# Two transformer layers: context attention, routed attention experts, sign-weight feed-forward

A Trainium2 kernel in raw Bass, and a series of changes to it. Each change is traced through the code, then its result is given.

Each stage is one or more blocks of per-engine programs, and within a block the programs order one another only through counting semaphores. The expert stage walks `ROUNDS` over 32 pairs of expert and batch: the PE projects queries and keys, ACT, DVE and GpSimd split each result into three entries of `parts`, and SP moves those by DMA into `qs[m % 2]` and `ks[m % 2]`. `maxima` and `row_max` find the row maxima, which `move_max` adds as two more rows of `qs[m % 2]`, and then `attend`, `values`, `turn_out`, `turn_norm` and `add` finish the pair. Where `expert` is set, `value` turns each awaited count into an expression in the loop's expert. The sign stage loads byte weights, turns them into `w0`, `w1` and `w2`, and runs three matmul layers on activations split into three parts.

## The inputs

The reference program's inputs, by name, type and shape:

~~~text
x: float32 [4, 512, 256]
ctx_1024: float32 [4, 64, 256]
mask_BxS2_bf1: bool [4, 64]
L0_xattn_Wq: float32 [256, 256]
L0_xattn_Wkv: float32 [256, 512]
L0_xattn_Wout: float32 [256, 256]
L0_ffn_rW1: float32 [128, 256]
L0_ffn_rb1: float32 [128]
L0_ffn_ln_g: float32 [128]
L0_ffn_ln_b: float32 [128]
L0_ffn_rW2: float32 [8, 128]
L0_ffn_rb2: float32 [8]
L0_ffn_qW: float32 [8, 256, 256]
L0_ffn_qb: float32 [8, 256]
L0_ffn_kW: float32 [8, 256, 256]
L0_ffn_kb: float32 [8, 256]
L0_ffn_vW: float32 [8, 256, 256]
L0_ffn_vb: float32 [8, 256]
L0_ffn_oW: float32 [8, 256, 256]
L0_ffn_ob: float32 [8, 256]
L1_xattn_Wq: float32 [256, 256]
L1_xattn_Wk: float32 [256, 256]
L1_xattn_Wv: float32 [256, 256]
L1_xattn_Wo: float32 [256, 256]
L1_xattn_pre_g: float32 [256]
L1_xattn_pre_b: float32 [256]
L1_xattn_ln_g: float32 [256]
L1_xattn_ln_b: float32 [256]
L1_ffn_k0: bool [512, 1024]
L1_ffn_k1: bool [1024, 1024]
L1_ffn_k2: bool [1024, 256]
L1_ffn_s0: float32 []
L1_ffn_s1: float32 []
L1_ffn_s2: float32 []
~~~

## The kernel

This version passes the check below. Parts that the changes do not touch are left out, as marked.

~~~python
from contextlib import ExitStack
import numpy as np
import concourse.bass as bass
from concourse import mybir
F32 = mybir.dt.float32
BF16 = mybir.dt.bfloat16
U8 = mybir.dt.uint8
U32 = mybir.dt.uint32
ALU = mybir.AluOpType
ACT = mybir.ActivationFunctionType
AX = mybir.AxisListType
P = 128
B, S, D = 4, 512, 256
T = B * S // P
TB = S // P
KC = D // P
S2 = 64
NCTX = B * S2
H0, H1 = 16, 8
E, HE, DH = 8, 16, 16
R1 = D // 2
FF = 1024
OC = FF // P
EPS = 1e-5
LOWEST = -3.4028234663852886e38
HC = HE // KC
G4 = 4
RING = 6
Q_PARTS, K_PARTS = (0, 0, 0, 1, 1, 2), (0, 1, 2, 0, 1, 0)
SPLIT_ROWS = len(Q_PARTS) * DH
MAX_ROWS = SPLIT_ROWS + 2
# ... lines 32 to 35 left out
    return ap.broadcast_to(shape)
def by(ap, n):
    dims = " ".join("abcdef"[:len(ap.shape) - 1])
    return ap.rearrange(f"{dims} (g n) -> {dims} g n", n=n)
class Steps:
    def __init__(self, engine, semaphore):
        self.engine, self.semaphore, self.count = engine, semaphore, 0
    def did(self, instruction):
        instruction.then_inc(self.semaphore, 1)
        self.count += 1
    def wait(self):
        self.engine.wait_ge(self.semaphore, self.count)
CONST_WIDTHS = (("ident", P), ("heads16", H0 // KC), ("heads8", H1 // KC), ("first", E), ("eps", 1), ("one", 1))
CONST = {name: slice(sum(w for _, w in CONST_WIDTHS[:i]), sum(w for _, w in CONST_WIDTHS[:i + 1]))
         for i, (name, _) in enumerate(CONST_WIDTHS)}
NCONST = sum(w for _, w in CONST_WIDTHS)
class Scope:
    def __init__(self, nc, name, stack):
        self.nc, self.name, self.stack = nc, name, stack
    def sem(self, name):
        return self.stack.enter_context(self.nc.semaphore(f"{self.name}_{name}"))
    def sems(self, names):
        return [self.sem(n) for n in names.split()]
    def sb(self, name, shape, dt=F32):
        return self.stack.enter_context(self.nc.sbuf_tensor(f"{self.name}_{name}", shape, dt))
def context_stage(nc, t, io, name, more):
    with ExitStack() as stack:
        sc = Scope(nc, name, stack)
# ... lines 64 to 70 left out
        @block.sync
        def _(sp):
            for out, src in loads:
                sp.dma_start(out[:], src).then_inc(loaded, 16)
        @block.vector
        def _(dve):
            dve.wait_ge(loaded, 16 * len(loads))
            steps = Steps(dve, own)
            for i in range(NCTX // P):
                steps.did(nc.vector.bn_stats(t.stats[:, i, :], cx[:, i, :]))
            steps.did(nc.vector.tensor_scalar(t.bound[:], mask[:], 0.5, -LOWEST, ALU.subtract, ALU.mult))
            steps.wait()
            steps.did(nc.vector.tensor_scalar(t.bound[:], t.bound[:], 2.0, None, ALU.mult))
            for i in range(NCTX // P):
                last = nc.vector.bn_aggr(t.mv[:, i, :], t.stats[:, i, :])
            last.then_inc(var_ready, 1)
            dve.wait_ge(std_ready, 1)
            steps.did(nc.vector.reciprocal(t.rstd[:, 0:2], t.std[:, 0:2]))
            steps.wait()
            for i in range(NCTX // P):
                last = nc.vector.tensor_scalar(cn[:, i, :], cx[:, i, :], t.mv[:, i, 0:1], t.rstd[:, i:i + 1],
                                               ALU.subtract, ALU.mult)
            last.then_inc(normed, 1)
        @block.scalar
        def _(act):
            act.wait_ge(var_ready, 1)
            nc.scalar.activation(t.std[:, 0:2], t.mv[:, 0:2, 1], ACT.Sqrt, bias=t.eps).then_inc(std_ready, 1)
            for c in range(KC):
                act.wait_ge(turned, c + 1)
                src = t.ps[:, c, 0:NCTX]
                nc.scalar.copy(t.ctxT[:, c, :], src)
                for a in range(2):
                    nc.scalar.copy(t.ctxT2[:, c, :, a, :], src.rearrange("p (b k) -> p b k", b=B))
            for c in range(KC):
                act.wait_ge(turned, KC + c + 1)
                nc.scalar.activation(t.ctxnT[:, c, :], t.ps[:, KC + c, 0:NCTX], ACT.Identity,
                                     bias=t.pre[:, 1, c:c + 1], scale=t.pre[:, 0, c:c + 1])
        @block.tensor
        def _(pe):
            pe.wait_ge(loaded, 16 * len(loads))
            for n, src in enumerate((cx, cn)):
                if n:
                    pe.wait_ge(normed, 1)
                for c in range(KC):
                    for i in range(NCTX // P):
                        last = nc.tensor.transpose(t.ps[:, n * KC + c, i * P:(i + 1) * P], src[:, i, c * P:(c + 1) * P],
                                                   t.ident)
                    last.then_inc(turned, 1)
def layernorm_stage(nc, t, name, affine=None, rounds=1):
    with ExitStack() as stack:
        sc = Scope(nc, name, stack)
# ... lines 122 to 126 left out
        def _(dve):
            steps = Steps(dve, own)
            for r in range(rounds):
                src = t.x if r == 0 else xn
                for b in range(B):
                    if r:
                        dve.wait_ge(xn_ready, b + 1)
                    for k in range(b * TB, (b + 1) * TB):
                        steps.did(nc.vector.bn_stats(t.stats[:, k, :], src[:, k, :]))
                    steps.wait()
                    for k in range(b * TB, (b + 1) * TB):
                        last = nc.vector.bn_aggr(t.mv[:, k, :], t.stats[:, k, :])
                    last.then_inc(var_ready, 1)
                for b in range(B):
                    dve.wait_ge(std_ready, r * B + b + 1)
                    steps.did(nc.vector.reciprocal(t.rstd[:, b * TB:(b + 1) * TB], t.std[:, b * TB:(b + 1) * TB]))
                    steps.wait()
                    for k in range(b * TB, (b + 1) * TB):
                        last = nc.vector.tensor_scalar(xn[:, k, :], src[:, k, :], t.mv[:, k, 0:1], t.rstd[:, k:k + 1],
                                                       ALU.subtract, ALU.mult)
                    last.then_inc(xn_ready, 1)
        @block.scalar
        def _(act):
            for j in range(rounds * B):
                b = j % B
                act.wait_ge(var_ready, j + 1)
                nc.scalar.activation(t.std[:, b * TB:(b + 1) * TB], t.mv[:, b * TB:(b + 1) * TB, 1], ACT.Sqrt,
                                     bias=t.eps).then_inc(std_ready, 1)
            for b in range(B):
                for c in range(KC):
                    act.wait_ge(turned, b * KC + c + 1)
                    out, bank = t.xnT[:, c, b * S:(b + 1) * S], t.ps[:, b * KC + c, :]
                    if affine is None:
                        nc.scalar.copy(out, bank)
                    else:
                        nc.scalar.activation(out, bank, ACT.Identity, bias=affine[1][:, c:c + 1],
                                             scale=affine[0][:, c:c + 1])
        @block.tensor
        def _(pe):
            for b in range(B):
                pe.wait_ge(xn_ready, (rounds - 1) * B + b + 1)
                for c in range(KC):
                    for i in range(TB):
                        last = nc.tensor.transpose(t.ps[:, b * KC + c, i * P:(i + 1) * P],
                                                   xn[:, b * TB + i, c * P:(c + 1) * P], t.ident)
                    last.then_inc(turned, 1)
def context_attention(nc, t, name, heads, weights, order, scale, rotary, keys_in, limit, rows):
    dh, hc = D // heads, heads // KC
    NK = heads * S2
    NC = NK // KC
    NB = NK // P
    sin_cos = ("cos", "sin") if rotary else ("cos",)
    with ExitStack() as outer:
        so = Scope(nc, name, outer)
        W = so.sb("w", [P, KC, len(order), D])
# ... lines 182 to 200 left out
            def _(sp):
                sp.dma_start(W[:], weights).then_inc(loaded, 16)
# ... lines 203 to 255 left out
                def _(pool):
                    for j, job in enumerate(jobs):
                        pool.wait_ge(taken, j + 1)
                        n = width(job)
                        nc.gpsimd.tensor_tensor(target(job), part[:, j % 2, 0, 0:n], part[:, j % 2, 1, 0:n], ALU.add)\
                            .then_inc(k_sum, 1)
            else:
                @block.scalar
                def _(act):
                    for j, job in enumerate(jobs):
                        act.wait_ge(made, j + 1)
                        nc.scalar.copy(target(job), t.ps[:, 2 * (j % 4), 0:width(job)]).then_inc(taken, 1)
        with ExitStack() as stack:
# ... lines 269 to 277 left out
            LAG = 2
# ... lines 279 to 343 left out
            def _(pool):
                for i in range(T):
                    pool.wait_ge(max_ready, i + 1)
                    pr = by(prob[:, i % 2, :], S2)
                    nc.gpsimd.tensor_tensor(pr, pr, bcast(mx[:, i % 2, :], 2, S2), ALU.subtract).then_inc(centred, 1)
            @block.scalar
            def _(act):
                for i in range(T + 1):
                    if i < T:
                        act.wait_ge(centred, i + 1)
                        nc.scalar.activation(prob[:, i % 2, :], prob[:, i % 2, :], ACT.Exp, scale=scale)\
                            .then_inc(exp_ready, 1)
                    if i >= 1:
                        j = i - 1
                        act.wait_ge(p_turned, j + 1)
                        if j >= 2:
                            act.wait_ge(o_ready, j - 1)
                        n = NB * P // 512
                        nc.scalar.copy(probT[:, j % 2, :].rearrange("p (a n) -> p a n", a=n), t.ps[:, 4:4 + n, :])\
                            .then_inc(p_evacuated, 1)
# ... lines 364 to 373 left out
            def _(sp):
                if rows is not None:
                    sp.dma_start(gb[:], rows).then_inc(rows_in, 16)
            @block.tensor
            def _(pe):
                for i in range(T + 1):
                    if i < T:
                        if rows is not None:
                            pe.wait_ge(normed, i + 1)
                        if i >= 2:
                            pe.wait_ge(evacuated, i - 1)
                        for c in range(KC):
                            last = nc.tensor.transpose(t.ps[:, i % 2, c * P:(c + 1) * P], o[:, i, c * P:(c + 1) * P], t.ident)
                        last.then_inc(turned, 1)
                    if i:
                        j = i - 1
                        pe.wait_ge(evacuated, j + 1)
                        if j >= 2:
                            pe.wait_ge(y_taken, j - 1)
                        for kc in range(KC):
                            last = nc.tensor.matmul(t.ps[:, 2 + j % 2, 0:D], oT[:, j % 2, kc * P:(kc + 1) * P],
                                                    w["o"][:, kc, :], start=kc == 0, stop=kc == KC - 1)
                        last.then_inc(y_ready, 1)
            @block.scalar
            def _(act):
                if rows is not None:
                    act.wait_ge(var_ready, 1)
                    nc.scalar.activation(t.std[:], t.mv[:, :, 1], ACT.Sqrt, bias=t.eps).then_inc(std_ready, 1)
                for i in range(T + 1):
                    if i < T:
                        act.wait_ge(turned, i + 1)
                        if i >= 2:
                            act.wait_ge(y_ready, i - 1)
                        nc.scalar.copy(oT[:, i % 2, :], t.ps[:, i % 2, 0:KC * P]).then_inc(evacuated, 1)
                    if i and rows is not None:
                        j = i - 1
                        act.wait_ge(y_ready, j + 1)
                        if j >= 2:
                            act.wait_ge(y_taken, j - 1)
                        nc.scalar.activation(gl[:, j % 2, :], t.ps[:, 2 + j % 2, 0:D], ACT.Gelu).then_inc(gelu_ready, 1)
# ... lines 414 to 447 left out
def router_stage(nc, t, io):
    with ExitStack() as stack:
# ... lines 450 to 469 left out
        def _(sp):
            for out, src in loads:
                sp.dma_start(out[:], src).then_inc(loaded, 16)
# ... lines 473 to 506 left out
        def _(act):
            for b in range(B):
                act.wait_ge(var_ready, b + 1)
                nc.scalar.activation(t.std[:, b * TB:(b + 1) * TB], t.mv[:, b * TB:(b + 1) * TB, 1], ACT.Sqrt,
                                     bias=t.eps).then_inc(std_ready, 1)
            for b in range(B):
                act.wait_ge(turned, b + 1)
                nc.scalar.activation(hT[:, b * S:(b + 1) * S], t.ps[:, b, :], ACT.Relu, bias=cols[:, 1:2],
                                     scale=cols[:, 0:1]).then_inc(relu_ready, 1)
            act.wait_ge(logits_in, 1)
            nc.scalar.activation(pr[:], lg[:], ACT.Exp).then_inc(exp_ready, 1)
            for b in range(B):
                act.wait_ge(gt_turned, b + 1)
                nc.scalar.copy(gT[:, b * S:(b + 1) * S], t.ps[0:E, b, :]).then_inc(gt_ready, 1)
        @block.vector
        def _(dve):
# ... lines 523 to 569 left out
            for k in range(T):
                dve.wait_ge(centred, k + 1)
                nc.vector.tensor_tensor(t.x[:, k, :], t.x[:, k, :],
                                        t.ps[:, 4 + k % 4, 0:D], ALU.add).then_inc(bias_ready, 1)
PAIRS = E * B
def round_steps(n):
# ... lines 576 to 607 left out
ROUNDS = range(-2, PAIRS + 1)
MISC = ("turn_out", "row_max", "turn_norm", "project", "add", "project_v")
MISC_LIST = [s for n in ROUNDS for s in round_steps(n) if s[0] in MISC]
MISC_AT = {step: i for i, step in enumerate(MISC_LIST)}
# ... lines 612 to 620 left out
class Rounds:
    def __init__(self, engine, nc, steps):
        self.engine, self.expert = engine, None
        self.n = 0
# ... lines 625 to 632 left out
    def walk(self, steps):
# ... lines 634 to 640 left out
        if end:
            end(self, self.n)
    def value(self, count, *args):
        m, rest = args[0], args[1:]
        v = count(m, *rest)
        if self.expert is None:
            return v
        step = count(m + B, *rest) - v
        assert v > 0 and step >= 0 and count(m + 2 * B, *rest) - v == 2 * step
        return self.expert * step + (v - step) if step else v
    def wait(self, semaphore, count, *args):
        v = self.value(count, *args)
        if self.expert is not None or v > 0:
            self.engine.wait_ge(semaphore, v)
    def wait_both(self, first, second):
        for semaphore, v in [(w[0], self.snapped(self.value(*w[1:]))) for w in (first, second)]:
            if self.expert is not None or v > 0:
                self.engine.wait_ge(semaphore, v)
    def snapped(self, value):
        return value if isinstance(value, int) else self.engine.snap(value)
    def expert_of(self, m):
        return m // B if self.expert is None else self.expert + (m // B - 1)
def expert_stage(nc, t, io):
    with ExitStack() as stack:
        sc = Scope(nc, "experts", stack)
        wqk_in, wv_in, wo_in = sc.sems("wqk_in wv_in wo_in")
        qk_moved, max_moved = sc.sems("qk_moved0 qk_moved1"), sc.sems("max_moved0 max_moved1")
        max_scores, maxed, scores, exped, summed, out_taken = sc.sems("max_scores maxed scores exped summed out_taken")
        misc_made, added, high_ready, rest_ready, mid_ready, low_ready, max_high, max_split, inverse, normed, \
            gate_ready, ones_ready, v_taken, turned_taken, sum_clear = sc.sems(
                "misc_made added high_ready rest_ready mid_ready low_ready max_high max_split inverse normed "
                "gate_ready ones_ready v_taken turned_taken sum_clear")
        QW = 4 * KC * P + 4
        VW = KC * D + D
# ... lines 675 to 690 left out
        MX = t.ps[:, 0:4, :]
        EX = t.ps[:, 4:6, :]
        OUT = t.ps[:, 6, :]
        SH = t.ps[:, 7, :]
# ... lines 695 to 703 left out
        freed = {"turn_out": (normed, sum_count), "row_max": (max_split, row_count), "turn_norm": (turned_taken, row_count),
                 "project": (rest_ready, project_count), "project_v": (v_taken, value_count), "add": (added, value_count)}
        block = stack.enter_context(nc.Block())
        @block.sync
        def _(sp):
            def load_qk(e):
                sp.dma_start(wqk[:], io["e_qk"][e]).then_inc(wqk_in, 16)
            def load_v(e):
                sp.dma_start(wv[:], io["e_v"][e]).then_inc(wv_in, 16)
            def load_o(e):
                sp.dma_start(wo[:], io["e_o"][e]).then_inc(wo_in, 16)
            def move_split(r, m, c):
                r.wait_both((low_ready, project_count, m, 2 * c + 1),
                            (scores, score_count, m - 2, HC * (c + 1) - 1, TB - 1))
                for a, (dst, order) in enumerate(((qs[m % 2], Q_PARTS), (ks[m % 2], K_PARTS))):
                    for g, part in enumerate(order):
                        sp.dma_start(dst[g * DH:(g + 1) * DH, c * HC:(c + 1) * HC, :], parts[:, 2 * c + a, part, :])\
                            .then_inc(qk_moved[c], 16)
            def move_max(r, m, c):
                r.wait_both((max_split, row_count, m, c), (scores, score_count, m - 2, HC * (c + 1) - 1, TB - 1))
                for a in range(2):
                    sp.dma_start(qs[m % 2][SPLIT_ROWS + a:SPLIT_ROWS + a + 1, c * HC:(c + 1) * HC, :], nm[:, c, a, :])\
                        .then_inc(max_moved[c], 16)
            def start(r, n):
                if 0 <= n + 1 < PAIRS:
                    move_split(r, n + 1, 1)
            def step(r, m, a):
                move_max(r, m, a)
            def projected(r, m, a):
                if a == 1:
                    move_split(r, m, 0)
            def end(r, n):
                for m, semaphore, count, last, load in ((n + 2, rest_ready, project_count, 3, load_qk),
                                                        (n + 1, v_taken, value_count, 1, load_v),
                                                        (n - 1, misc_made, lambda m, a: misc_count(m, "add", a), 1, load_o)):
                    if m % B == B - 1 and B - 1 <= m < PAIRS - 1:
                        r.wait(semaphore, count, m, last)
                        if r.expert is not None:
                            sp.wait_ge(semaphore, 1)
                        load(r.expert_of(m + 1))
            load_qk(0)
            load_v(0)
            load_o(0)
            Rounds(sp, nc, {"start": start, "row_max": step, "project": projected, "end": end})
        @block.tensor
        def _(pe):
            def shared(r, kind, m, a):
                at = MISC_AT[kind, m, a]
                if at:
                    kind, m, a = MISC_LIST[at - 1]
                    r.wait(*freed[kind], m, a)
            def maxima(r, m, a):
                h, half = divmod(a, 2)
                if h % HC == 0 and half == 0:
                    r.wait(qk_moved[h // HC], moved_count, m)
                r.wait(maxed, lambda m: max_count(m, h, half) - 2, m)
                for q in range(2 * half, 2 * half + 2):
                    last = nc.tensor.matmul(MX[:, q, :], qs[m % 2][0:SPLIT_ROWS, h, q * P:(q + 1) * P],
                                            ks[m % 2][0:SPLIT_ROWS, h, :], start=True, stop=True)
                last.then_inc(max_scores, 1)
            def attend(r, m, a):
                h, half = divmod(a, 2)
                if h % HC == 0 and half == 0:
                    r.wait(max_moved[h // HC], max_moved_count, m)
                if m == 0 and a == 0:
                    pe.wait_ge(ones_ready, 4)
                for k in (2 * half, 2 * half + 1):
                    r.wait(exped, lambda m: score_count(m, h, k) - 2, m)
                    nc.tensor.matmul(EX[:, k % 2, :], ks[m % 2][:, h, k * P:(k + 1) * P], qs[m % 2][:, h, :],
                                     start=True, stop=True).then_inc(scores, 1)
            def values(r, m, a):
                g, k = divmod(a, TB)
                if k == 0:
                    r.wait(exped, score_count, m, G4 * g + G4 - 1, TB - 1)
                    r.wait(out_taken, lambda m: sum_count(m, g) - 1, m)
                if m == 0 and a == 0:
                    pe.wait_ge(sum_clear, 1)
                if a == 0:
                    r.wait(v_taken, value_count, m, 1)
                for j in range(G4):
                    h = G4 * g + j
# ... lines 785 to 788 left out
            def turn_out(r, m, g):
                shared(r, "turn_out", m, g)
                r.wait(out_taken, sum_count, m, g)
                for q in range(TB):
                    last = nc.tensor.transpose(SH[:, q * P:(q + 1) * P], out_sb[:, g % 2, q * P:(q + 1) * P], t.ident)
                last.then_inc(misc_made, 1)
            def row_max(r, m, c):
                shared(r, "row_max", m, c)
                r.wait(maxed, max_count, m, HC * (c + 1) - 1, 1)
                for q in range(TB):
                    last = nc.tensor.transpose(SH[0:HC, q * P:(q + 1) * P], nmx[:, q, c * HC:(c + 1) * HC], t.ident)
                last.then_inc(misc_made, 1)
            def turn_norm(r, m, c):
                shared(r, "turn_norm", m, c)
                r.wait(normed, lambda m: sum_count(m, 2 * c + 1), m)
                for q in range(TB):
                    last = nc.tensor.transpose(SH[:, q * P:(q + 1) * P], on[:, q, c * P:(c + 1) * P], t.ident)
                last.then_inc(misc_made, 1)
            def project(r, m, a):
                shared(r, "project", m, a)
                c, w = divmod(a, 2)
                if m % B == 0 and a == 0:
                    r.wait(wqk_in, lambda m: 16 * (m // B + 1), m)
                for kc in range(KC):
                    col = ((w * KC + c) * KC + kc) * P
                    last = nc.tensor.matmul(SH, wqk[:, col:col + P], t.xnT[:, kc, (m % B) * S:(m % B + 1) * S],
                                            start=kc == 0, stop=kc == KC - 1)
                last.then_inc(misc_made, 1)
            def project_v(r, m, half):
                shared(r, "project_v", m, half)
                if m % B == 0 and half == 0:
                    r.wait(wv_in, lambda m: 16 * (m // B + 1), m)
                for i in range(2):
                    tok = (m % B) * S + (2 * half + i) * P
                    for kc in range(KC):
                        last = nc.tensor.matmul(SH[:, i * D:(i + 1) * D], t.xnT[:, kc, tok:tok + P],
                                                wv[:, kc * D:(kc + 1) * D], start=kc == 0, stop=kc == KC - 1)
                last.then_inc(misc_made, 1)
            def add(r, m, half):
                shared(r, "add", m, half)
                if half == 0:
                    r.wait(turned_taken, row_count, m, KC - 1)
                    if m % B == 0:
                        r.wait(wo_in, lambda m: 16 * (m // B + 1), m)
                for i in range(2):
                    q = 2 * half + i
                    for kc in range(KC):
                        last = nc.tensor.matmul(SH[:, i * D:(i + 1) * D], onT[:, kc, q * P:(q + 1) * P],
                                                wo[:, kc * D:(kc + 1) * D], start=kc == 0, stop=kc == KC - 1)
                last.then_inc(misc_made, 1)
            Rounds(pe, nc, {"maxima": maxima, "attend": attend, "values": values, "turn_out": turn_out,
                            "row_max": row_max, "turn_norm": turn_norm, "project": project, "project_v": project_v,
                            "add": add})
        @block.scalar
        def _(act):
            def attend(r, m, a):
                h, half = divmod(a, 2)
                if half == 0:
                    r.wait(summed, lambda m: values_before(m, h), m)
                for k in (2 * half, 2 * half + 1):
                    r.wait(scores, score_count, m, h, k)
                    nc.scalar.activation(prob[:, ring_slot(m, h), k, :], EX[:, k % 2, :], ACT.Exp, scale=DH ** -0.5)\
                        .then_inc(exped, 1)
            def project(r, m, a):
                r.wait(misc_made, misc_count, m, "project", a)
                if m >= 1:
                    r.wait(qk_moved[a // 2], moved_count, m - 1)
                w = a % 2
                bias = wqk[:, 4 * KC * P + w * KC + a // 2:4 * KC * P + w * KC + a // 2 + 1]
                nc.scalar.activation(parts[:, a, 0, :], SH, ACT.Identity, bias=bias).then_inc(high_ready, 1)
            def values(r, m, a):
                g, k = divmod(a, TB)
                if k < TB - 1:
                    return
                r.wait(summed, sum_count, m, g)
                if m * HE // G4 + g >= 2:
                    pm, pg = divmod(m * (HE // G4) + g - 2, HE // G4)
                    r.wait(misc_made, lambda x: misc_count(x, "turn_out", pg), pm)
                nc.scalar.copy(out_sb[:, g % 2, :], OUT).then_inc(out_taken, 1)
            def turn_norm(r, m, c):
                r.wait(misc_made, misc_count, m, "turn_norm", c)
                nc.scalar.copy(onT[:, c, :], SH).then_inc(turned_taken, 1)
            Rounds(act, nc, {"attend": attend, "project": project, "values": values, "turn_norm": turn_norm})
        @block.vector
        def _(dve):
# ... lines 874 to 878 left out
            def project(r, m, a):
                r.wait(high_ready, project_count, m, a)
                k = 4 * m + a
                if k >= 2:
                    r.wait(low_ready, lambda m: project_count(m, a) - 2, m)
                w = a % 2
                bias = wqk[:, 4 * KC * P + w * KC + a // 2:4 * KC * P + w * KC + a // 2 + 1]
                nc.vector.scalar_tensor_tensor(rest[:, a % 2, :], SH, bias, parts[:, a, 0, :], ALU.add, ALU.subtract)\
                    .then_inc(rest_ready, 1)
            def project_v(r, m, half):
                r.wait(misc_made, misc_count, m, "project_v", half)
                if m >= 2:
                    r.wait(summed, sum_count, m - 2, HE // G4 - 1)
                for i in range(2):
                    last = nc.vector.tensor_tensor(vs[m % 2][:, 2 * half + i, :, 0:DH], by(SH[:, i * D:(i + 1) * D], DH),
                                                   by(wv[:, KC * D:VW], DH), ALU.add)
                last.then_inc(v_taken, 1)
            def row_max(r, m, c):
                r.wait(misc_made, misc_count, m, "row_max", c)
                if m >= 1:
                    r.wait(max_moved[c], max_moved_count, m - 1)
                nc.vector.tensor_copy(nm[:, c, 0, :], SH[0:HC, :]).then_inc(max_high, 1)
                r.wait(max_high, row_count, m, c)
                nc.vector.tensor_tensor(nm[:, c, 1, :], SH[0:HC, :], nm[:, c, 0, :], ALU.subtract).then_inc(max_split, 1)
            def turn_out(r, m, g):
                r.wait(misc_made, misc_count, m, "turn_out", g)
                heads = SH.rearrange("p (q j d) -> p q j d", q=TB, j=G4)
                nc.vector.reciprocal(rinv[:], heads[:, :, :, DH]).then_inc(inverse, 1)
                r.wait(inverse, sum_count, m, g)
                for q in range(TB):
                    last = nc.vector.tensor_tensor(by(on[:, q, g * G4 * DH:(g + 1) * G4 * DH], DH), heads[:, q, :, 0:DH],
                                                   bcast(rinv[:, q, :], 2, DH), ALU.mult)
                last.then_inc(normed, 1)
            def add(r, m, half):
                if half == 0:
                    nc.vector.tensor_copy(gate[:], t.gates[:, r.expert_of(m), (m % B) * TB:(m % B + 1) * TB])\
                        .then_inc(gate_ready, 1)
                r.wait(misc_made, misc_count, m, "add", half)
                r.wait(gate_ready, lambda m: m + 1, m)
                for i in range(2):
                    q = 2 * half + i
# ... lines 920 to 922 left out
            nc.vector.memset(OUT, 0.0).then_inc(sum_clear, 1)
            for i in range(2):
                nc.vector.memset(ks[i][SPLIT_ROWS:MAX_ROWS, :, :], 1.0).then_inc(ones_ready, 1)
                nc.vector.memset(vs[i][:, :, :, DH:DH + 1], 1.0).then_inc(ones_ready, 1)
            Rounds(dve, nc, {"maxima": maxima, "project": project, "project_v": project_v, "row_max": row_max,
                             "turn_out": turn_out, "add": add})
        @block.gpsimd
        def _(pool):
            def project(r, m, a):
                r.wait(rest_ready, project_count, m, a)
                if m >= 1:
                    r.wait(qk_moved[a // 2], moved_count, m - 1)
                nc.gpsimd.tensor_tensor(parts[:, a, 1, :], rest[:, a % 2, :], t.one.broadcast_to([P, S]), ALU.mult)\
                    .then_inc(mid_ready, 1)
                r.wait(mid_ready, project_count, m, a)
                nc.gpsimd.tensor_tensor(parts[:, a, 2, :], rest[:, a % 2, :], parts[:, a, 1, :], ALU.subtract)\
                    .then_inc(low_ready, 1)
            Rounds(pool, nc, {"project": project})
def sign_stage(nc, t, io):
    with ExitStack() as stack:
        sc = Scope(nc, "sign", stack)
        loaded, w_ready, x_high, x_rest, x_mid, x_low = sc.sems("loaded w_ready x_high x_rest x_mid x_low")
        made, kept, high, left, mid, low, y_ready, y_added, stored = sc.sems("made kept high left mid low y_ready y_added stored")
        words = [sc.sb(f"words{i}", [P, rows, width // 4], U32)
                 for i, (rows, width) in enumerate(((2 * KC, FF), (OC, FF), (OC, D)))]
        signs = [w[:].bitcast(U8) for w in words]
        w0 = sc.sb("w0", [P, KC, FF], BF16)
        w1 = sc.sb("w1", [P, OC, FF], BF16)
        w2 = sc.sb("w2", [P, OC, D], BF16)
        sv = sc.sb("sv", [P, 3])
        sv4 = sc.sb("sv4", [P, 3])
        xp = sc.sb("xp", [P, 2, 3, KC, S], BF16)
        xr = sc.sb("xr", [P, 2, KC * S])
        hp = [sc.sb(f"hp{i}", [P, 3, OC, S], BF16) for i in range(2)]
        hf = sc.sb("hf", [P, 2, S])
        hr = sc.sb("hr", [P, 2, S])
        loads = list(zip(words, (io["k0"], io["k1"], io["k2"]))) + [(sv, io["sv"])]
        block = stack.enter_context(nc.Block())
        @block.sync
        def _(sp):
            for out, src in loads:
                sp.dma_start(out[:], src).then_inc(loaded, 16)
            for b in range(B):
                sp.wait_ge(y_added, (b + 1) * TB)
                sp.dma_start(io["out"][:, b * TB:(b + 1) * TB, :], t.x[:, b * TB:(b + 1) * TB, :]).then_inc(stored, 16)
            sp.wait_ge(stored, 16 * B)
        @block.gpsimd
        def _(pool):
            for b in range(B):
                xv = xr[:, b % 2, :].rearrange("p (c s) -> p c s", c=KC)
                if b >= 2:
                    pool.wait_ge(made, (2 * (b - 2) + 1) * OC)
                pool.wait_ge(x_rest, b + 1)
                nc.gpsimd.tensor_copy(xp[:, b % 2, 1, :, :], xv).then_inc(x_mid, 1)
                pool.wait_ge(x_mid, b + 1)
                nc.gpsimd.tensor_tensor(xp[:, b % 2, 2, :, :], xv, xp[:, b % 2, 1, :, :], ALU.subtract).then_inc(x_low, 1)
        @block.tensor
        def _(pe):
            pe.wait_ge(w_ready, 3)
            for b in range(B):
                for layer, (w, src, n) in enumerate(((w0, xp[:, b % 2, :, :, :], KC), (w1, hp[0], OC))):
                    if layer == 0:
                        pe.wait_ge(x_low, b + 1)
                    else:
                        pe.wait_ge(low, (2 * b + 1) * OC)
                    for c in range(OC):
                        u = (2 * b + layer) * OC + c
# ... lines 990 to 995 left out
                        last.then_inc(made, 1)
                pe.wait_ge(low, (2 * b + 2) * OC)
                for i in range(TB):
                    j = b * TB + i
# ... lines 1000 to 1007 left out
        def _(act):
            act.wait_ge(w_ready, 3)
            def x_parts(b):
                if b >= 2:
                    act.wait_ge(made, (2 * (b - 2) + 1) * OC)
                nc.scalar.copy(xp[:, b % 2, 0, :, :], t.xnT[:, :, b * S:(b + 1) * S]).then_inc(x_high, 1)
            x_parts(0)
            for b in range(B):
                for layer in range(2):
                    if layer == 0 and b + 1 < B:
                        x_parts(b + 1)
                    for c in range(OC):
# ... lines 1020 to 1024 left out
                            .then_inc(kept, 1)
                        act.wait_ge(kept, u + 1)
                        if c == 0 and b:
                            if layer == 0:
                                act.wait_ge(made, 2 * b * OC)
                            else:
                                act.wait_ge(y_ready, b * TB)
                        nc.scalar.copy(hp[layer][:, 0, c, :], hf[:, u % 2, :]).then_inc(high, 1)
        @block.vector
        def _(dve):
            dve.wait_ge(loaded, 16 * len(loads))
            nc.vector.tensor_tensor(w0[:], signs[0][:, 0:KC, :], signs[0][:, KC:2 * KC, :], ALU.subtract)
            nc.vector.tensor_scalar(w1[:], signs[1], 2.0, -1.0, ALU.mult, ALU.add).then_inc(w_ready, 1)
            nc.vector.tensor_scalar(w2[:], signs[2], 2.0, -1.0, ALU.mult, ALU.add).then_inc(w_ready, 1)
            nc.vector.tensor_scalar(sv4[:, 0:1], sv[:, 0:1], 4.0, None, ALU.mult)
            nc.vector.tensor_scalar(sv4[:, 1:2], sv[:, 1:2], 2.0, None, ALU.mult).then_inc(w_ready, 1)
            def x_parts(b):
                xv = xr[:, b % 2, :].rearrange("p (c s) -> p c s", c=KC)
                dve.wait_ge(x_high, b + 1)
                if b >= 2:
                    dve.wait_ge(x_low, b - 1)
                nc.vector.tensor_tensor(xv, t.xnT[:, :, b * S:(b + 1) * S], xp[:, b % 2, 0, :, :], ALU.subtract)\
                    .then_inc(x_rest, 1)
            x_parts(0)
            for b in range(B):
                for layer in range(2):
# ... lines 1051 to 1062 left out
                for i in range(TB):
                    j = b * TB + i
                    dve.wait_ge(y_ready, j + 1)
                    nc.vector.scalar_tensor_tensor(t.x[:, j, :], t.ps[:, 4 + j % 4, 0:D], sv[:, 2:3], t.x[:, j, :],
                                                   ALU.mult, ALU.add).then_inc(y_added, 1)
class State:
    pass
STAGES = 5
def build(nc, io):
    with ExitStack() as stack:
        sc = Scope(nc, "main", stack)
        t = State()
        t.ps = stack.enter_context(nc.psum_tensor("ps", [P, 8, 512], F32))
        t.const = sc.sb("const", [P, NCONST])
        t.x = sc.sb("x", [P, T, D])
        t.xnT = sc.sb("xnT", [P, KC, B * S])
        t.gates = sc.sb("gates", [P, E, T])
        t.stats = sc.sb("stats", [P, T, 6])
        t.mv = sc.sb("mv", [P, T, 2])
        t.std = sc.sb("std", [P, T])
        t.rstd = sc.sb("rstd", [P, T])
        t.ident = t.const[:, CONST["ident"]]
        t.eps = t.const[:, CONST["eps"]]
        t.one = t.const[:, CONST["one"]]
        t.heads = {16: t.const[:, CONST["heads16"]], 8: t.const[:, CONST["heads8"]]}
        for layer in range(2):
            with ExitStack() as inner:
                si = Scope(nc, f"context{layer}", inner)
                t.ctxT = si.sb("ctxT", [P, KC, NCTX])
                t.ctxT2 = si.sb("ctxT2", [P, KC, B, 2, S2])
                t.ctxnT = si.sb("ctxnT", [P, KC, NCTX])
                t.bound = si.sb("bound", [P, NCTX])
                t.pre = si.sb("pre", [P, 2, KC])
                if layer == 0:
                    rot = si.sb("rot", [P, 2, S])
                    t.rot = [rot[:, 0, :], rot[:, 1, :]]
# ... lines 1099 to 1114 left out
        else:
            done = sc.sem("done")
            with nc.Block() as block:
                @block.sync
                def _(sp):
                    sp.dma_start(io["out"], t.x[:]).then_inc(done, 16)
                    sp.wait_ge(done, 16)
def constants():
    const = np.zeros((P, NCONST), np.float32)
    rows = np.arange(P)
    const[:, CONST["ident"]] = np.eye(P)
    for heads in (H0, H1):
        const[:, CONST[f"heads{heads}"]] = rows[:, None] // (D // heads) == np.arange(heads // KC)[None]
    const[:, CONST["first"]] = np.arange(E, 0, -1)
    const[:, CONST["eps"]] = EPS
    const[:, CONST["one"]] = 1
    dh = D // H0
    div = np.exp(np.arange(0, dh, 2, dtype=np.float32) * np.float32(-np.log(10000.0) / dh))
    angle = (np.arange(S, dtype=np.float32)[:, None] * div).T
    which = rows % dh
    sign = np.where(which < dh // 2, -1, 1).astype(np.float32)[:, None]
    rot = np.stack([np.cos(angle)[which % (dh // 2)], np.sin(angle)[which % (dh // 2)] * sign], 1)
    return const, rot.astype(np.float32)
def lay_out(i):
    f = lambda name: np.asarray(i[name])
    chunks = lambda w: w.reshape(w.shape[0] // P, P, -1).transpose(1, 0, 2)
    rep = lambda row: np.broadcast_to(row, (P,) + row.shape)
    cols = lambda v: v.reshape(-1, P).T
# ... lines 1143 to 1158 left out
    order = np.arange(D).reshape(KC, HC, DH).transpose(0, 2, 1).reshape(KC, P)
    qk, biases = [], []
    for n in "qk":
        w = f(f"L0_ffn_{n}W").transpose(0, 2, 1)
        w = w.reshape(E, KC, P, D)[:, :, :, order]
        qk.append(w.transpose(0, 2, 3, 1, 4).reshape(E, P, -1))
        biases.append(f(f"L0_ffn_{n}b")[:, order].transpose(0, 2, 1))
    a["e_qk"] = np.concatenate(qk + biases, 2)
    wide = lambda w: w.transpose(0, 2, 1).reshape(E, KC, P, D).transpose(0, 2, 1, 3).reshape(E, P, KC * D)
    a["e_v"] = np.concatenate([wide(f("L0_ffn_vW")), np.broadcast_to(f("L0_ffn_vb")[:, None], (E, P, D))], 2)
    a["e_o"] = wide(f("L0_ffn_oW"))
    for n in range(3):
        a[f"k{n}"] = np.ascontiguousarray(chunks(f(f"L1_ffn_k{n}").view(np.uint8))).view(np.uint32)
    a["sv"] = np.stack([np.broadcast_to(f(f"L1_ffn_s{n}").reshape(()), (P,)) for n in range(3)], 1)
    return {n: np.ascontiguousarray(v) for n, v in a.items()}
def kernel(**inputs):
    import concourse.bacc as bacc
    from concourse.bass_utils import run_bass_kernel_spmd
    arrays = lay_out(inputs)
    nc = bacc.Bacc("TRN2", target_bir_lowering=False, num_devices=1)
    io = {n: nc.dram_tensor(f"in_{n}", v.shape, mybir.dt.from_np(v.dtype), kind="ExternalInput").ap()
          for n, v in arrays.items()}
    io["out"] = nc.dram_tensor("out_x", (P, T, D), F32, kind="ExternalOutput").ap()
    build(nc, io)
    r = run_bass_kernel_spmd(nc, [{f"in_{n}": v for n, v in arrays.items()}], core_ids=[0])
    out = r.results[0]["out_x"]
    return np.ascontiguousarray(out.transpose(1, 0, 2)).reshape(B, S, D)
~~~

## The check

Each version is built for the chip and then run in the instruction-level simulator with its race detector on. The run must end, and the outputs must be finite and agree with the reference within bounds. A version can fail by a data race (a PSUM bank conflict among them), a semaphore race, a deadlock, NaN or inf, wrong values, a read of memory that it has not written, or a refusal by the build. The simulator fills memory that was never written with NaN and refuses most reads of bytes that still belong to an earlier tile.

## Change 1, to the kernel above

~~~diff
--- before.py
+++ after.py
@@ -652,12 +652,6 @@
         v = self.value(count, *args)
         if self.expert is not None or v > 0:
             self.engine.wait_ge(semaphore, v)
-    def wait_both(self, first, second):
-        for semaphore, v in [(w[0], self.snapped(self.value(*w[1:]))) for w in (first, second)]:
-            if self.expert is not None or v > 0:
-                self.engine.wait_ge(semaphore, v)
-    def snapped(self, value):
-        return value if isinstance(value, int) else self.engine.snap(value)
     def expert_of(self, m):
         return m // B if self.expert is None else self.expert + (m // B - 1)
 def expert_stage(nc, t, io):
@@ -713,14 +707,17 @@
             def load_o(e):
                 sp.dma_start(wo[:], io["e_o"][e]).then_inc(wo_in, 16)
             def move_split(r, m, c):
-                r.wait_both((low_ready, project_count, m, 2 * c + 1),
-                            (scores, score_count, m - 2, HC * (c + 1) - 1, TB - 1))
+                r.wait(low_ready, project_count, m, 2 * c + 1)
+                if m >= 2:
+                    r.wait(scores, score_count, m - 2, HC * (c + 1) - 1, TB - 1)
                 for a, (dst, order) in enumerate(((qs[m % 2], Q_PARTS), (ks[m % 2], K_PARTS))):
                     for g, part in enumerate(order):
                         sp.dma_start(dst[g * DH:(g + 1) * DH, c * HC:(c + 1) * HC, :], parts[:, 2 * c + a, part, :])\
                             .then_inc(qk_moved[c], 16)
             def move_max(r, m, c):
-                r.wait_both((max_split, row_count, m, c), (scores, score_count, m - 2, HC * (c + 1) - 1, TB - 1))
+                r.wait(max_split, row_count, m, c)
+                if m >= 2:
+                    r.wait(scores, score_count, m - 2, HC * (c + 1) - 1, TB - 1)
                 for a in range(2):
                     sp.dma_start(qs[m % 2][SPLIT_ROWS + a:SPLIT_ROWS + a + 1, c * HC:(c + 1) * HC, :], nm[:, c, a, :])\
                         .then_inc(max_moved[c], 16)
@@ -733,14 +730,18 @@
                 if a == 1:
                     move_split(r, m, 0)
             def end(r, n):
-                for m, semaphore, count, last, load in ((n + 2, rest_ready, project_count, 3, load_qk),
-                                                        (n + 1, v_taken, value_count, 1, load_v),
-                                                        (n - 1, misc_made, lambda m, a: misc_count(m, "add", a), 1, load_o)):
-                    if m % B == B - 1 and B - 1 <= m < PAIRS - 1:
-                        r.wait(semaphore, count, m, last)
-                        if r.expert is not None:
-                            sp.wait_ge(semaphore, 1)
-                        load(r.expert_of(m + 1))
+                m = n + 2
+                if m % B == B - 1 and B - 1 <= m < PAIRS - 1:
+                    r.wait(rest_ready, project_count, m, 3)
+                    load_qk(r.expert_of(m + 1))
+                m = n + 1
+                if m % B == B - 1 and B - 1 <= m < PAIRS - 1:
+                    r.wait(v_taken, value_count, m, 1)
+                    load_v(r.expert_of(m + 1))
+                m = n - 1
+                if m % B == B - 1 and B - 1 <= m < PAIRS - 1:
+                    r.wait(misc_made, misc_count, m, "add", 1)
+                    load_o(r.expert_of(m + 1))
             load_qk(0)
             load_v(0)
             load_o(0)
@@ -932,8 +933,7 @@
                 r.wait(rest_ready, project_count, m, a)
                 if m >= 1:
                     r.wait(qk_moved[a // 2], moved_count, m - 1)
-                nc.gpsimd.tensor_tensor(parts[:, a, 1, :], rest[:, a % 2, :], t.one.broadcast_to([P, S]), ALU.mult)\
-                    .then_inc(mid_ready, 1)
+                nc.gpsimd.tensor_copy(parts[:, a, 1, :], rest[:, a % 2, :]).then_inc(mid_ready, 1)
                 r.wait(mid_ready, project_count, m, a)
                 nc.gpsimd.tensor_tensor(parts[:, a, 2, :], rest[:, a % 2, :], parts[:, a, 1, :], ALU.subtract)\
                     .then_inc(low_ready, 1)
@@ -1083,7 +1083,6 @@
         t.rstd = sc.sb("rstd", [P, T])
         t.ident = t.const[:, CONST["ident"]]
         t.eps = t.const[:, CONST["eps"]]
-        t.one = t.const[:, CONST["one"]]
         t.heads = {16: t.const[:, CONST["heads16"]], 8: t.const[:, CONST["heads8"]]}
         for layer in range(2):
             with ExitStack() as inner:
@@ -1127,7 +1126,6 @@
         const[:, CONST[f"heads{heads}"]] = rows[:, None] // (D // heads) == np.arange(heads // KC)[None]
     const[:, CONST["first"]] = np.arange(E, 0, -1)
     const[:, CONST["eps"]] = EPS
-    const[:, CONST["one"]] = 1
     dh = D // H0
     div = np.exp(np.arange(0, dh, 2, dtype=np.float32) * np.float32(-np.log(10000.0) / dh))
     angle = (np.arange(S, dtype=np.float32)[:, None] * div).T
~~~

The change replaces `wait_both` with separate unsnapped waits, writes out the three loads in `end` without the extra `wait_ge`, and makes the GpSimd multiply by `t.one` a `tensor_copy`. Two things are to be checked: whether each load in `end` waits for its buffer's last reader and fetches the next expert, and whether `tensor_copy` leaves in `parts[:, a, 1, :]` the value the product gave.

`wqk` is read by the PE in `project` and, for its bias, by ACT and DVE; the DVE instruction that counts `rest_ready` stands behind `misc_made` and `high_ready`, so index 3 closes all three. `wv` is last read by the DVE add that counts `v_taken`, `wo` by the `add` matmul that counts `misc_made`. Each load keeps that wait. At m = 3, `expert_of(4)` is 1, the next expert. The dropped `sp.wait_ge(semaphore, 1)` followed a count that `assert v > 0` keeps at 1 or more.

The product was `rest` times 1, exact in fp32. `tensor_copy` writes the same value to the same destination, and after `mid_ready` the low part is `rest` minus what was stored.

In `move_split` and `move_max` both waits still precede the DMAs. For m = 0 and 1 the `scores` count is 0 or less and was skipped before. Where `expert` is set, `wait_both` passed every m through `assert v > 0`, so m is at least 2 there and the guard drops nothing.

Verdict: it passes the check.

Result: the version passed the check.

## Change 2, to the kernel above

~~~diff
--- before.py
+++ after.py
@@ -652,12 +652,6 @@
         v = self.value(count, *args)
         if self.expert is not None or v > 0:
             self.engine.wait_ge(semaphore, v)
-    def wait_both(self, first, second):
-        for semaphore, v in [(w[0], self.snapped(self.value(*w[1:]))) for w in (first, second)]:
-            if self.expert is not None or v > 0:
-                self.engine.wait_ge(semaphore, v)
-    def snapped(self, value):
-        return value if isinstance(value, int) else self.engine.snap(value)
     def expert_of(self, m):
         return m // B if self.expert is None else self.expert + (m // B - 1)
 def expert_stage(nc, t, io):
@@ -713,14 +707,17 @@
             def load_o(e):
                 sp.dma_start(wo[:], io["e_o"][e]).then_inc(wo_in, 16)
             def move_split(r, m, c):
-                r.wait_both((low_ready, project_count, m, 2 * c + 1),
-                            (scores, score_count, m - 2, HC * (c + 1) - 1, TB - 1))
+                r.wait(low_ready, project_count, m, 2 * c + 1)
+                if m >= 2:
+                    r.wait(scores, score_count, m - 2, HC * (c + 1) - 1, TB - 1)
                 for a, (dst, order) in enumerate(((qs[m % 2], Q_PARTS), (ks[m % 2], K_PARTS))):
                     for g, part in enumerate(order):
                         sp.dma_start(dst[g * DH:(g + 1) * DH, c * HC:(c + 1) * HC, :], parts[:, 2 * c + a, part, :])\
                             .then_inc(qk_moved[c], 16)
             def move_max(r, m, c):
-                r.wait_both((max_split, row_count, m, c), (scores, score_count, m - 2, HC * (c + 1) - 1, TB - 1))
+                r.wait(max_split, row_count, m, c)
+                if m >= 2:
+                    r.wait(scores, score_count, m - 2, HC * (c + 1) - 1, TB - 1)
                 for a in range(2):
                     sp.dma_start(qs[m % 2][SPLIT_ROWS + a:SPLIT_ROWS + a + 1, c * HC:(c + 1) * HC, :], nm[:, c, a, :])\
                         .then_inc(max_moved[c], 16)
@@ -737,10 +734,11 @@
                                                         (n + 1, v_taken, value_count, 1, load_v),
                                                         (n - 1, misc_made, lambda m, a: misc_count(m, "add", a), 1, load_o)):
                     if m % B == B - 1 and B - 1 <= m < PAIRS - 1:
+                        expert = r.expert_of(m + 1)
+                        if r.expert is not None:
+                            expert = sp.snap(expert)
                         r.wait(semaphore, count, m, last)
-                        if r.expert is not None:
-                            sp.wait_ge(semaphore, 1)
-                        load(r.expert_of(m + 1))
+                        load(expert)
             load_qk(0)
             load_v(0)
             load_o(0)
~~~

The change replaces `wait_both` with two successive unsnapped waits, the `scores` one under `m >= 2`, and in `end` snaps the expert index before the wait and drops the extra `wait_ge`. Two things are to be checked: whether both waits in `move_split` and `move_max` use the right counts inside the expert loop, and whether the snapped `expert` names the expert that each load must fetch.

`attend` counts `scores` 64 times a pair, `project` counts `low_ready` four times and `row_max` counts `max_split` twice. Over B = 4 pairs the steps in `value` are 256, 16 and 8, so at trip `expert` each wait stands 4(expert - 1) pairs on from the pair that its code names, as before. With `expert` None, m = 0 and 1 gave `scores` counts of 0 or less, which were skipped. Where `expert` is set, `wait_both` ran every m through `assert v > 0`, so `m >= 2` removes no wait there. The Trainium skill's DMA page puts a semaphore wait on the issuing sequencer before dispatch, so SP passes both waits before it sends a DMA.

`expert_of(m + 1)` is `(m + 1) // B` outside the loop, 1 after pair 3. Inside it adds `(m + 1) // B - 1` to `self.expert`, which is the expert of pair m + 1 + 4(expert - 1). `snap` holds that value; only a wait lies between it and `load(expert)`. That wait still names `rest_ready`, `v_taken` or `misc_made`, and the dropped wait for 1 followed a larger or equal count.

Verdict: it passes the check.

Result: the version passed the check.

## Change 3, on top of change 1

~~~diff
--- before.py
+++ after.py
@@ -5,7 +5,6 @@
 F32 = mybir.dt.float32
 BF16 = mybir.dt.bfloat16
 U8 = mybir.dt.uint8
-U32 = mybir.dt.uint32
 ALU = mybir.AluOpType
 ACT = mybir.ActivationFunctionType
 AX = mybir.AxisListType
@@ -943,9 +942,7 @@
         sc = Scope(nc, "sign", stack)
         loaded, w_ready, x_high, x_rest, x_mid, x_low = sc.sems("loaded w_ready x_high x_rest x_mid x_low")
         made, kept, high, left, mid, low, y_ready, y_added, stored = sc.sems("made kept high left mid low y_ready y_added stored")
-        words = [sc.sb(f"words{i}", [P, rows, width // 4], U32)
-                 for i, (rows, width) in enumerate(((2 * KC, FF), (OC, FF), (OC, D)))]
-        signs = [w[:].bitcast(U8) for w in words]
+        signs = [sc.sb("signs0", [P, 2 * KC, FF], U8), sc.sb("signs1", [P, OC, FF], U8), sc.sb("signs2", [P, OC, D], U8)]
         w0 = sc.sb("w0", [P, KC, FF], BF16)
         w1 = sc.sb("w1", [P, OC, FF], BF16)
         w2 = sc.sb("w2", [P, OC, D], BF16)
@@ -956,7 +953,7 @@
         hp = [sc.sb(f"hp{i}", [P, 3, OC, S], BF16) for i in range(2)]
         hf = sc.sb("hf", [P, 2, S])
         hr = sc.sb("hr", [P, 2, S])
-        loads = list(zip(words, (io["k0"], io["k1"], io["k2"]))) + [(sv, io["sv"])]
+        loads = list(zip(signs, (io["k0"], io["k1"], io["k2"]))) + [(sv, io["sv"])]
         block = stack.enter_context(nc.Block())
         @block.sync
         def _(sp):
@@ -1034,8 +1031,8 @@
         def _(dve):
             dve.wait_ge(loaded, 16 * len(loads))
             nc.vector.tensor_tensor(w0[:], signs[0][:, 0:KC, :], signs[0][:, KC:2 * KC, :], ALU.subtract)
-            nc.vector.tensor_scalar(w1[:], signs[1], 2.0, -1.0, ALU.mult, ALU.add).then_inc(w_ready, 1)
-            nc.vector.tensor_scalar(w2[:], signs[2], 2.0, -1.0, ALU.mult, ALU.add).then_inc(w_ready, 1)
+            nc.vector.tensor_scalar(w1[:], signs[1][:], 2.0, -1.0, ALU.mult, ALU.add).then_inc(w_ready, 1)
+            nc.vector.tensor_scalar(w2[:], signs[2][:], 2.0, -1.0, ALU.mult, ALU.add).then_inc(w_ready, 1)
             nc.vector.tensor_scalar(sv4[:, 0:1], sv[:, 0:1], 4.0, None, ALU.mult)
             nc.vector.tensor_scalar(sv4[:, 1:2], sv[:, 1:2], 2.0, None, ALU.mult).then_inc(w_ready, 1)
             def x_parts(b):
@@ -1166,7 +1163,7 @@
     a["e_v"] = np.concatenate([wide(f("L0_ffn_vW")), np.broadcast_to(f("L0_ffn_vb")[:, None], (E, P, D))], 2)
     a["e_o"] = wide(f("L0_ffn_oW"))
     for n in range(3):
-        a[f"k{n}"] = np.ascontiguousarray(chunks(f(f"L1_ffn_k{n}").view(np.uint8))).view(np.uint32)
+        a[f"k{n}"] = chunks(f(f"L1_ffn_k{n}").view(np.uint8))
     a["sv"] = np.stack([np.broadcast_to(f(f"L1_ffn_s{n}").reshape(()), (P,)) for n in range(3)], 1)
     return {n: np.ascontiguousarray(v) for n, v in a.items()}
 def kernel(**inputs):
~~~

The change declares the three sign buffers directly as U8 tensors, loads them as bytes, and has `lay_out` pass uint8 arrays in place of uint32 words viewed as bytes. Two things are to be checked: whether the DMAs place in `signs` the same bytes, in the same order, as the word loads did, and whether the operands that build `w0`, `w1` and `w2` address the same elements as before.

In `lay_out`, `chunks` turns each byte matrix into partition, row chunk and byte, and the last line makes it contiguous. The version it starts from viewed that array as uint32, which groups four neighbouring bytes of the last axis and moves none. `k0` therefore goes from [128, 4, 256] words to [128, 4, 1024] bytes, and `signs0` has that shape; `signs1` is 8 x 1024 and `signs2` 8 x 256 a partition. Each partition gets 4096, 8192 and 2048 bytes in the old order. The DRAM dtype follows from `mybir.dt.from_np(v.dtype)`, so source and destination are both uint8 and no cast arises.

`signs` held byte views made by `bitcast(U8)`; it now holds the tensors. `signs[0][:, 0:KC, :]` and `signs[0][:, KC:2 * KC, :]` still take row chunks 0 to 1 and 2 to 3, and `signs[1][:]` and `signs[2][:]` are the whole buffers. `loads` still has four entries, so the DVE waits for 64 on `loaded` before it reads any of them, and `w0`, `w1` and `w2` come from the same bytes.

Verdict: it passes the check.

Result: the version passed the check.
